# Macaron attention kernel: row-max exchange split into two head groups, exp passes started earlier, gate computation split across two slots

A Trainium2 kernel in raw Bass, reviewed for correctness before it was run.

## The reference

~~~python
import numpy as np
import jax
import jax.numpy as jnp
def _softmax(x, axis=-1):
    return jax.nn.softmax(x, axis=axis)
def _gelu(x):
    return jax.nn.gelu(x, approximate=True)
def _silu(x):
    return jax.nn.silu(x)
def _sigmoid(x):
    return jax.nn.sigmoid(x)
def _layernorm(x, axis=-1, eps=1e-05):
    m = jnp.mean(x, axis=axis, keepdims=True)
    v = jnp.var(x, axis=axis, keepdims=True)
    return (x - m) / jnp.sqrt(v + eps)
def _scatter_add(tgt, idx, src, axis=0):
    return tgt.at[idx].add(src)
def _segment_sum(src, seg, n):
    return jax.ops.segment_sum(src, seg, n)
kernel_name = 'mk_macaron_d1_jaxref_r8_a850a0'
def setup_inputs(seed: int=0):
    np.random.seed(seed)
    _w = jnp.asarray
    def _L0_attn_setup():
        import jax, jax.numpy as jnp
        import numpy as np
        D_MODEL = 128
        NUM_HEADS = 16
        HEAD_DIM = D_MODEL // NUM_HEADS
        ALPHA = 1.0
        key = jax.random.key(seed)
        ks = jax.random.split(key, 9)
        B, T, D = (2, 256, D_MODEL)
        s = 1.0 / np.sqrt(D)
        inp = {'x': jax.random.normal(ks[0], (B, T, D), dtype=jnp.float32), 'Wq': jax.random.uniform(ks[1], (D, D), jnp.float32, -s, s), 'bq': jax.random.uniform(ks[2], (D,), jnp.float32, -s, s), 'Wk': jax.random.uniform(ks[3], (D, D), jnp.float32, -s, s), 'bk': jax.random.uniform(ks[4], (D,), jnp.float32, -s, s), 'Wv': jax.random.uniform(ks[5], (D, D), jnp.float32, -s, s), 'bv': jax.random.uniform(ks[6], (D,), jnp.float32, -s, s), 'Wo': jax.random.uniform(ks[7], (D, D), jnp.float32, -s, s), 'bo': jax.random.uniform(ks[8], (D,), jnp.float32, -s, s)}
        return inp
    _L0_attn_in = _L0_attn_setup()
    def _L0_ffn_setup():
        import jax, jax.numpy as jnp
        import numpy as np
        B, T, D, E, K = (2, 256, 128, 8, 2)
        H = 2 * D
        key = jax.random.key(seed)
        ks = jax.random.split(key, 5)
        s = 0.02
        return {'x': jax.random.normal(ks[0], (B, T, D), jnp.float32), 'Wr': jax.random.normal(ks[1], (D, E), jnp.float32) * s, 'br': jnp.zeros((E,), jnp.float32), 'W1': jax.random.normal(ks[2], (E, D, H), jnp.float32) * s, 'b1': jnp.zeros((E, H), jnp.float32), 'W2': jax.random.normal(ks[3], (E, H, D), jnp.float32) * s, 'b2': jnp.zeros((E, D), jnp.float32)}
    _L0_ffn_in = _L0_ffn_setup()
    _d = {'L0_attn_x': _L0_attn_in['x'], 'L0_attn_Wq': _L0_attn_in['Wq'], 'L0_attn_bq': _L0_attn_in['bq'], 'L0_attn_Wk': _L0_attn_in['Wk'], 'L0_attn_bk': _L0_attn_in['bk'], 'L0_attn_Wv': _L0_attn_in['Wv'], 'L0_attn_bv': _L0_attn_in['bv'], 'L0_attn_Wo': _L0_attn_in['Wo'], 'L0_attn_bo': _L0_attn_in['bo'], 'L0_ffn_Wr': _L0_ffn_in['Wr'], 'L0_ffn_br': _L0_ffn_in['br'], 'L0_ffn_W1': _L0_ffn_in['W1'], 'L0_ffn_b1': _L0_ffn_in['b1'], 'L0_ffn_W2': _L0_ffn_in['W2'], 'L0_ffn_b2': _L0_ffn_in['b2']}
    _x0 = _d['L0_attn_x']
    _d['L0_attn_x'] = jax.random.normal(jax.random.fold_in(jax.random.key(seed), 1), (32, 256, 128), dtype=_x0.dtype)
    del _x0
    return _d
def reference(L0_attn_x, L0_attn_Wq, L0_attn_bq, L0_attn_Wk, L0_attn_bk, L0_attn_Wv, L0_attn_bv, L0_attn_Wo, L0_attn_bo, L0_ffn_Wr, L0_ffn_br, L0_ffn_W1, L0_ffn_b1, L0_ffn_W2, L0_ffn_b2):
    def _L0_attn_ref(x, Wq, bq, Wk, bk, Wv, bv, Wo, bo):
        import jax, jax.numpy as jnp
        import numpy as np
        D_MODEL = 128
        NUM_HEADS = 16
        HEAD_DIM = D_MODEL // NUM_HEADS
        ALPHA = 1.0
        B, T, D = x.shape
        H, hd = (NUM_HEADS, HEAD_DIM)
        def split_heads(y):
            return y.reshape(B, T, H, hd).transpose(0, 2, 1, 3)
        Q = split_heads(x @ Wq.T + bq)
        K = split_heads(x @ Wk.T + bk)
        V = split_heads(x @ Wv.T + bv)
        scores = jnp.einsum('bhid,bhjd->bhij', Q, K) / jnp.sqrt(jnp.float32(hd))
        t = jnp.arange(T)
        delta = t[:, None] - t[None, :]
        causal_mask = delta < 0
        decay = jnp.where(causal_mask, 0.0, -delta.astype(jnp.float32) ** ALPHA)
        scores = jnp.where(causal_mask, -jnp.inf, scores) + decay
        attn = jax.nn.softmax(scores, axis=-1)
        out = jnp.einsum('bhij,bhjd->bhid', attn, V)
        out = out.transpose(0, 2, 1, 3).reshape(B, T, D)
        return out @ Wo.T + bo
    def _L0_ffn_ref(x, Wr, br, W1, b1, W2, b2):
        import jax, jax.numpy as jnp
        import numpy as np
        B, T, D, E, K = (2, 256, 128, 8, 2)
        H = 2 * D
        logits = jnp.einsum('btd,de->bte', x, Wr) + br
        topv, topi = jax.lax.top_k(logits, K)
        sel_mask = jax.nn.one_hot(topi, E, dtype=logits.dtype).sum(-2) > 0
        neg_inf = jnp.finfo(logits.dtype).min
        gates = jax.nn.softmax(jnp.where(sel_mask, logits, neg_inf), axis=-1)
        h = jax.nn.relu(jnp.einsum('btd,edh->bteh', x, W1) + b1)
        out = jnp.einsum('bte,bteh,ehd->btd', gates, h, W2)
        out = out + jnp.einsum('bte,ed->btd', gates, b2)
        return out
    x = L0_attn_x
    x = x + 0.5 * _L0_ffn_ref(_layernorm(x, axis=-1), L0_ffn_Wr, L0_ffn_br, L0_ffn_W1, L0_ffn_b1, L0_ffn_W2, L0_ffn_b2)
    x = x + _L0_attn_ref(_layernorm(x, axis=-1), L0_attn_Wq, L0_attn_bq, L0_attn_Wk, L0_attn_bk, L0_attn_Wv, L0_attn_bv, L0_attn_Wo, L0_attn_bo)
    x = x + 0.5 * _L0_ffn_ref(_layernorm(x, axis=-1), L0_ffn_Wr, L0_ffn_br, L0_ffn_W1, L0_ffn_b1, L0_ffn_W2, L0_ffn_b2)
    return x
_drawn_inputs = setup_inputs
def setup_inputs(seed=0):
    import zlib
    import numpy as np
    out = dict(_drawn_inputs(seed))
    spreads = {'L0_ffn_br': (0.0, 0.1), 'L0_ffn_b1': (0.0, 0.555), 'L0_ffn_b2': (0.0, 0.1)}
    factors = {'L0_attn_bq': 8.0, 'L0_attn_bk': 8.0}
    for name, (base, spread) in spreads.items():
        noise = np.random.default_rng([zlib.crc32(name.encode()), seed]).standard_normal(out[name].shape)
        drawn = base * np.exp(spread * noise) if base else spread * noise
        out[name] = jnp.asarray(drawn.astype(out[name].dtype))
    for name, factor in factors.items():
        out[name] = (out[name] * factor).astype(out[name].dtype)
    return out
~~~

## The kernel before

This version passed the check below.

Parts that the change does not touch are left out, as marked.

~~~python
import concourse.bass as bass
from concourse import mybir
from contextlib import ExitStack
F32 = mybir.dt.float32
F32R = mybir.dt.float32r
BF16 = mybir.dt.bfloat16
ALU = mybir.AluOpType
ACT = mybir.ActivationFunctionType
AX = mybir.AxisListType
P = 128
D = 128
T = 256
B = 32
CH = 512
TT = CH // P
NC = B * T // CH
H, HD = 16, 8
E, HID = 8, 256
EPS = 1e-5
QSCALE = 1.0 / float(HD) ** 0.5
PIECES = 6
ROWS_QK = PIECES * HD
ROWS_A = ROWS_QK + 2
ROWS_M = ROWS_A + 3
MASKED = ((0, 128), (0, 64), (64, 64))
ROWS_B = ROWS_M + 2 * len(MASKED)
HSLOT = 16
LOOP_FROM, LOOP_TO = 2, 14
def call_ff1(k):
    return k if k < 2 else 2 * k - 2
def call_ff2(k):
    return 2 * k + 3 if k < NC - 2 else 16 + k
def steps(c):
    def there(k):
        return 0 <= k < NC
    places = [(k, place) for k in range(19, 32) for place in range(3)]
    exp_at = [places[u * len(places) // (2 * H)] for u in range(2 * H)]
    out = []
    if there(c + 2) and c + 2 >= 2:
        out.append(("load_x", c + 2))
    for k in range(32):
        if k < HSLOT and there(c + 1):
            out.append(("up", 1, c + 1, k))
        if k >= HSLOT and there(c - 1):
            out.append(("up", 2, c - 1, k - HSLOT))
        def score(place):
            if there(c) and k < H and place != 1:
                out.append(("score_max", c, k, place // 2))
            if there(c) and (k, place) in exp_at:
                u = exp_at.index((k, place))
                out.append(("score_exp", c, u // 2, u % 2))
                if u % 8 == 2 and u > 8:
                    out.append(("pv", c, u // 8 - 1))
        down = None
        if k < 2 and there(c - 2):
            down = ("down", 2, c - 2, 14 + k)
        if 2 <= k < 18 and there(c + 1):
            down = ("down", 1, c + 1, k - 2)
        if k >= 18 and there(c - 1):
            down = ("down", 2, c - 1, k - 18)
        score(0)
# ... lines 62 to 69 left out
        if there(c - 1):
# ... lines 71 to 79 left out
                out.append(("ln_stats", 2, c - 1))
            if k == 9:
                out.append(("ln_apply", 2, c - 1))
            if k == 10:
                out.append(("transpose_x", 2, c - 1))
            if k == 11:
                out.append(("route", 2, c - 1))
            if k == 12:
                out.append(("gate", 2, c - 1))
            if k == 14:
                out.append(("transpose_g", 2, c - 1))
            if k == 15:
                out.append(("bias_down", 2, c - 1))
        if there(c) and k == 16:
            out.append(("split_max", c))
        if there(c) and k == 17:
            out.append(("send_max", c))
        if there(c + 1):
            if k == 18:
                out.append(("ln_stats", 0, c + 1))
            if k == 19:
                out.append(("ln_apply", 0, c + 1))
            if k == 20:
                out.append(("transpose_x", 0, c + 1))
            if k == 21:
                out.append(("project_q", c + 1))
# ... lines 106 to 109 left out
        if there(c + 2):
            if k == 24:
                out.append(("ln_stats", 1, c + 2))
            if k == 25:
                out.append(("ln_apply", 1, c + 2))
            if k == 26:
                out.append(("transpose_x", 1, c + 2))
            if k == 27:
                out.append(("route", 1, c + 2))
            if k == 28:
                out.append(("gate", 1, c + 2))
            if k == 30:
                out.append(("transpose_g", 1, c + 2))
            if k == 31:
                out.append(("bias_down", 1, c + 2))
    return out
SHARED = ("normalise", "transpose_o", "project_o", "transpose_x", "route", "gate", "transpose_g",
          "bias_down", "send_max", "project_q", "project_k", "project_v")
SHARED_AT = {s: n for n, s in enumerate(s for c in range(-2, NC + 2) for s in steps(c) if s[0] in SHARED)}
def macaron_kernel(nc, x, wq, bq, wk, bk, wv, bv, wo, bo, wr, br, w1, b1, w2, b2,
                   ident, ident_b, mask, tri, qrows, krows, zq, zk, out):
    x_v = x.rearrange("(c t p) d -> c p t d", t=TT, p=P)
    out_v = out.rearrange("(c t p) d -> c p t d", t=TT, p=P)
    with ExitStack() as ctx:
        def sb(name, shape, dt=F32):
            return ctx.enter_context(nc.sbuf_tensor(name, shape, dt))
        def sem(name):
            return ctx.enter_context(nc.semaphore(name))
# ... lines 138 to 192 left out
        k_f = sb("k_f", [P, CH])
        q_rest = sb("q_rest", [P, CH])
        k_rest = sb("k_rest", [P, CH])
        q_part = sb("q_part", [P, 3, CH], BF16)
        k_part = sb("k_part", [P, 3, CH], BF16)
        q_st = [sb(f"q_st{i}", [P, H // 2, CH], BF16) for i in range(2)]
        k_st = [sb(f"k_st{i}", [P, H // 2, CH], BF16) for i in range(2)]
        v_st = [sb(f"v_st{i}", [P, TT, H, 32]) for i in range(2)]
        mx = sb("mx", [P, TT, H])
        neg_mx = sb("neg_mx", [P, TT, 2, H // 2])
        mx_rest = sb("mx_rest", [P, TT * H])
        mx_part = sb("mx_part", [P, TT, 3, H], BF16)
        mx_t = sb("mx_t", [3 * H, CH], BF16)
        prob = sb("prob", [P, 8, 2, 3, P])
        o_t = sb("o_t", [P, 4, CH])
        o_rec = sb("o_rec", [P, H])
        o_n = sb("o_n", [P, TT, D])
        o_nt = sb("o_nt", [P, CH])
        up_ps = ctx.enter_context(nc.psum_tensor("up_ps", [P, 2, CH], F32))
        down_ps = ctx.enter_context(nc.psum_tensor("down_ps", [P, 2, TT, D], F32))
        score_ps = ctx.enter_context(nc.psum_tensor("score_ps", [P, 2, CH], F32))
        o_ps = ctx.enter_context(nc.psum_tensor("o_ps", [P, CH], F32))
        shared_ps = ctx.enter_context(nc.psum_tensor("shared_ps", [P, CH], F32))
# ... lines 216 to 236 left out
        gates_done = sem("gates_done")
        gate_exp = sem("gate_exp")
        qsplit = sem("qsplit")
        ksplit = sem("ksplit")
        qk_out = sem("qk_out")
        qk_in = sem("qk_in")
        max_filled = sem("max_filled")
        max_taken = sem("max_taken")
        max_step = sem("max_step")
        max_in = sem("max_in")
        exp_filled = sem("exp_filled")
        exp_done = sem("exp_done")
        causal_done = sem("causal_done")
        pv_filled = sem("pv_filled")
        o_copied = sem("o_copied")
        rec_done = sem("rec_done")
        held = sem("held")
        x2_seeded = sem("x2_seeded")
        LOADS = 26
        GATE_STEPS, SPLIT_STEPS, MAX_STEPS = 10, 4, 5
        block = ctx.enter_context(nc.Block())
        class Phase:
            def __init__(self, c, i=None):
                self.c, self.i = c, i
            def count(self, f):
                if self.i is None:
                    return f(0)
                return f(0) + self.i * (f(2) - f(0))
        def phases(eng, body):
            for c in range(-2, LOOP_FROM):
                body(Phase(c))
            with eng.Fori(0, (LOOP_TO - LOOP_FROM) // 2) as i:
                for c in range(LOOP_FROM, LOOP_FROM + 2):
                    body(Phase(c, i))
            for c in range(LOOP_TO, NC + 2):
                body(Phase(c))
        def shared_count(ph, s):
            def f(o):
                at = s[:-1] + (s[-1] + o,) if s[0] in ("transpose_x", "route", "gate", "transpose_g", "bias_down", "transpose_o",
                                                       "project_o", "send_max", "project_q", "project_k",
                                                       "project_v") else (s[0], s[1] + o, s[2])
                return SHARED_AT[at] + 1
            return ph.count(f)
        def call(which, k):
            return call_ff1(k) if which == 1 else call_ff2(k)
        def hold(eng):
            eng.sem_inc(held, 1)
        def ln_count(ph, which, k, per):
            return ph.count(lambda o: per * (k + o if which == 0 else call(which, k + o)))
        @block.sync
        def _(sp):
            for dst, src in ((w1_f[:, :], w1), (w2_sb[:, :, :, :], w2), (b1_sb[:, :], b1), (b2_sb[:, :], b2),
# ... lines 289 to 292 left out
                             (mask_sb[:, :], mask), (tri_sb[:, :, :].rearrange("p e f -> p (e f)"),
                                                       tri.partition_broadcast(P))):
                sp.dma_start(dst, src).then_inc(loaded, 16)
            for st, rows in ((q_st, qrows), (k_st, krows)):
                sp.dma_start(st[0][ROWS_QK:64, :, :], rows).then_inc(loaded, 16)
            for st, rows in ((q_st, qrows), (k_st, krows)):
                for i, a in ((0, 1), (1, 0), (1, 1)):
                    sp.dma_start(st[i][64 * a + ROWS_QK:64 * a + 64, :, :], rows).then_inc(loaded, 16)
            for k in range(2):
                sp.dma_start(x_in[:, k, :, :], x_v[k]).then_inc(x_loaded[k], 16)
            def body(ph):
                for s in steps(ph.c):
                    if s[0] == "load_x":
                        k = s[1]
                        sp.wait_ge(shared_emptied, shared_count(ph, ("bias_down", 1, k - 2)))
                        hold(sp)
                        sp.dma_start(x_in[:, k % 2, :, :], x_v[ph.count(lambda o: k + o)])\
                            .then_inc(x_loaded[k % 2], 16)
                    if s[0] == "store":
                        k = s[1]
                        sp.wait_ge(down_added, ph.count(lambda o: 16 * call_ff2(k + o) + 16))
                        hold(sp)
                        sp.dma_start(out_v[ph.count(lambda o: k + o)], y_out[:, k % 2, :, :])\
                            .then_inc(out_stored[k % 2], 16)
                    if s[0] == "send_max":
                        c = s[1]
                        sp.wait_ge(shared_emptied, shared_count(ph, s))
                        hold(sp)
                        for a in range(2):
                            for piece in range(3):
                                row = 64 * a + ROWS_A + piece
                                src = piece * H + a * (H // 2)
                                sp.dma_start(q_st[c % 2][row:row + 1, :, :], mx_t[src:src + H // 2, :])\
                                    .then_inc(max_in, 16)
                    if s[0] == "project_v":
                        c = s[1]
                        sp.wait_ge(qsplit, ph.count(lambda o: SPLIT_STEPS * (c + o + 1)))
                        hold(sp)
                        for z, part, dup in ((zq, q_part, False), (zk, k_part, True)):
                            if dup:
                                sp.wait_ge(ksplit, ph.count(lambda o: SPLIT_STEPS * (c + o + 1)))
                                hold(sp)
                                src = (part[:, 0:1, :].broadcast_to([P, 3, CH]),
# ... lines 336 to 338 left out
                            for (r0, r1), sr in zip(((0, 3), (3, 5), (5, 6)), src):
                                sp.dma_start(z[c % 2, :, r0:r1, :], sr).then_inc(qk_out, 16)
                        sp.wait_ge(qk_out, ph.count(lambda o: 96 * (c + o + 1)))
                        hold(sp)
                        if c >= 2:
                            sp.wait_ge(exp_filled, ph.count(lambda o: 2 * H * (c + o - 1)))
                            hold(sp)
                        for z, st in ((zq, q_st), (zk, k_st)):
                            zr = z[c % 2].rearrange("(t a d) r n -> a (d r) t n", a=2, d=HD)
                            for a in range(2):
                                sp.dma_start(st[c % 2][64 * a:64 * a + ROWS_QK, :, :], zr[a]).then_inc(qk_in, 16)
            phases(sp, body)
            for k in range(2):
                sp.wait_ge(out_stored[k], 16 * NC // 2)
        @block.gpsimd
        def _(pool):
# ... lines 355 to 410 left out
        def _(act):
            act.wait_ge(loaded, 16 * LOADS)
            act.wait_ge(weights_split, 7)
            def body(ph):
                for s in steps(ph.c):
# ... lines 416 to 436 left out
                    if s[0] == "transpose_x" and s[1] == 0:
                        k = s[2]
                        act.wait_ge(shared_filled, shared_count(ph, s))
                        if k >= 1:
                            act.wait_ge(xsplit, ph.count(lambda o: 2 * (k + o)))
                        nc.scalar.activation(xt[:, :], shared_ps[:, :], ACT.Copy).then_inc(shared_emptied, 1)
                    if s[0] == "transpose_x" and s[1] > 0:
                        which, k = s[1], s[2]
                        n = call(which, k)
                        act.wait_ge(shared_filled, shared_count(ph, s))
                        if n >= 2:
                            act.wait_ge(up_filled, ph.count(lambda o: HSLOT * (call(which, k + o) - 1)))
                        nc.scalar.activation(xf_hi[:, n % 2, :], shared_ps[:, :], ACT.Copy).then_inc(xf_hi_done, 1)
                    if s[0] == "route":
                        act.wait_ge(shared_filled, shared_count(ph, s))
                        nc.scalar.activation(logit_t[:, :], shared_ps[0:E, :], ACT.Identity, bias=br_sb[:, 0:1])\
                            .then_inc(shared_emptied, 1)
                    if s[0] == "gate":
                        which, k = s[1], s[2]
                        act.wait_ge(gate_step, ph.count(lambda o: GATE_STEPS * call(which, k + o) + 2))
                        nc.scalar.activation(expd[:, :, :], below[:, :, :], ACT.Exp).then_inc(gate_exp, 1)
                    if s[0] == "transpose_g":
                        act.wait_ge(shared_filled, shared_count(ph, s))
                        nc.scalar.activation(gates_t[:, :], shared_ps[0:E, :], ACT.Copy).then_inc(shared_emptied, 1)
                    if s[0] == "project_q":
                        c = s[1]
                        act.wait_ge(shared_filled, shared_count(ph, s))
                        if c >= 1:
                            act.wait_ge(qsplit, ph.count(lambda o: SPLIT_STEPS * (c + o)))
                        nc.scalar.activation(q_f[:, :], shared_ps[:, :], ACT.Identity, bias=bqs_sb[:, 0:1],
                                             scale=QSCALE).then_inc(shared_emptied, 1)
                    if s[0] == "project_k":
                        c = s[1]
                        act.wait_ge(shared_filled, shared_count(ph, s))
                        if c >= 1:
                            act.wait_ge(ksplit, ph.count(lambda o: SPLIT_STEPS * (c + o)))
                        nc.scalar.activation(k_f[:, :], shared_ps[:, :], ACT.Identity, bias=bk_sb[:, 0:1])\
                            .then_inc(shared_emptied, 1)
                    if s[0] == "send_max":
                        c = s[1]
                        act.wait_ge(shared_filled, shared_count(ph, s))
                        if c >= 1:
                            act.wait_ge(max_in, ph.count(lambda o: 96 * (c + o)))
                        nc.scalar.activation(mx_t[:, :], shared_bf[0:3 * H, 0:CH], ACT.Copy)\
                            .then_inc(shared_emptied, 1)
                    if s[0] == "transpose_o":
                        act.wait_ge(shared_filled, shared_count(ph, s))
                        nc.scalar.activation(o_nt[:, :], shared_ps[:, :], ACT.Copy).then_inc(shared_emptied, 1)
            phases(act, body)
        @block.vector
        def _(dve):
            dve.wait_ge(loaded, 16 * LOADS)
            w1_hi_f, w1_hi_r = w1_hi[:, :].bitcast(F32), w1_hi[:, :]
# ... lines 490 to 492 left out
            nc.vector.tensor_copy(wqk_hi[:, :, :], wqk_f[:, :, :]).then_inc(weights_split, 1)
            nc.vector.tensor_scalar(bqs_sb[:, :], bq_sb[:, :], QSCALE, None, ALU.mult).then_inc(weights_split, 1)
            dve.wait_ge(rows_cleared, 2)
            nc.vector.tensor_copy(wr_hi[:, 0:E], wr_f[:, :]).then_inc(weights_split, 1)
            dve.wait_ge(weights_split, 4)
            nc.vector.tensor_tensor(wr_lo[:, 0:E], wr_f[:, :], wr_hi[:, 0:E].bitcast(F32), ALU.subtract)\
                .then_inc(weights_split, 1)
            nc.vector.tensor_tensor(w1_lo[:, :], w1_f[:, :], w1_hi_f, ALU.subtract).then_inc(weights_split, 1)
            nc.vector.tensor_tensor(wqk_lo[:, :, :], wqk_f[:, :, :], wqk_hi[:, :, :].bitcast(F32), ALU.subtract)\
                .then_inc(weights_split, 1)
            def body(ph):
                for s in steps(ph.c):
# ... lines 505 to 565 left out
                    if s[0] == "transpose_x" and s[1] > 0:
                        which, k = s[1], s[2]
                        n = call(which, k)
                        dve.wait_ge(xf_hi_done, ph.count(lambda o: call(which, k + o) + 1))
                        nc.vector.tensor_tensor(xf_lo[:, n % 2, :], shared_ps[:, :], xf_hi[:, n % 2, :].bitcast(F32),
                                                ALU.subtract).then_inc(shared_emptied, 1)
                    if s[0] == "gate":
                        which, k = s[1], s[2]
                        n = call(which, k)
                        def step(j):
                            dve.wait_ge(gate_step, ph.count(lambda o: GATE_STEPS * call(which, k + o) + j))
                        dve.wait_ge(shared_filled, shared_count(ph, s))
                        if n >= 1:
                            dve.wait_ge(gate_exp, ph.count(lambda o: call(which, k + o)))
                        nc.vector.tensor_copy(logit[:, :, :], shared_ps[:, 0:TT * E].rearrange("p (t e) -> p t e", e=E))\
                            .then_inc(shared_emptied, 1)
                        dve.wait_ge(shared_emptied, shared_count(ph, s))
                        nc.vector.tensor_reduce(out=top[:, :], in_=logit[:, :, :], op=ALU.max, axis=AX.X)\
                            .then_inc(gate_step, 1)
                        step(1)
                        nc.vector.tensor_tensor(below[:, :, :], logit[:, :, :],
                                                top[:, :].unsqueeze(2).broadcast_to([P, TT, E]), ALU.subtract)\
                            .then_inc(gate_step, 1)
                        other = logit[:, :, :].unsqueeze(2).broadcast_to([P, TT, E, E])
                        own = logit[:, :, :].unsqueeze(3).broadcast_to([P, TT, E, E])
                        nc.vector.tensor_tensor(beats[:, :, :, :], other, own, ALU.is_gt).then_inc(gate_step, 1)
                        nc.vector.tensor_tensor(ties[:, :, :, :], other, own, ALU.is_equal).then_inc(gate_step, 1)
                        step(4)
                        nc.vector.tensor_tensor(ties[:, :, :, :], ties[:, :, :, :],
                                                tri_sb[:, :, :].unsqueeze(1).broadcast_to([P, TT, E, E]), ALU.mult)\
                            .then_inc(gate_step, 1)
                        step(5)
                        nc.vector.tensor_tensor(beats[:, :, :, :], beats[:, :, :, :], ties[:, :, :, :], ALU.add)\
                            .then_inc(gate_step, 1)
                        step(6)
                        nc.vector.tensor_reduce(out=rank[:, :, :], in_=beats[:, :, :, :], op=ALU.add, axis=AX.X)\
                            .then_inc(gate_step, 1)
                        step(7)
                        dve.wait_ge(gate_exp, ph.count(lambda o: call(which, k + o) + 1))
                        nc.vector.scalar_tensor_tensor(out=chosen[:, :, :], in0=rank[:, :, :], scalar=1.5,
                                                       in1=expd[:, :, :], op0=ALU.is_lt, op1=ALU.mult)\
                            .then_inc(gate_step, 1)
                        step(8)
                        nc.vector.tensor_reduce(out=gsum[:, :], in_=chosen[:, :, :], op=ALU.add, axis=AX.X)\
                            .then_inc(gate_step, 1)
                        step(9)
                        nc.vector.reciprocal(grec[:, :], gsum[:, :]).then_inc(gate_step, 1)
                        step(10)
                        nc.vector.scalar_tensor_tensor(out=gates[:, n % 2, :, :], in0=chosen[:, :, :], scalar=0.5,
                                                       in1=grec[:, :].unsqueeze(2).broadcast_to([P, TT, E]),
                                                       op0=ALU.mult, op1=ALU.mult).then_inc(gates_done, 1)
                    if s[0] == "bias_down":
                        which, k = s[1], s[2]
                        res, acc = (x_in, x1) if which == 1 else (x2, y_out)
                        dve.wait_ge(shared_filled, shared_count(ph, s))
                        if which == 1 and k >= 2:
                            dve.wait_ge(x2_seeded, ph.count(lambda o: k + o - 1))
# ... lines 623 to 627 left out
                    if s[0] == "project_q":
                        c = s[1]
                        def step(j):
                            dve.wait_ge(qsplit, ph.count(lambda o: SPLIT_STEPS * (c + o) + j))
                        dve.wait_ge(shared_emptied, shared_count(ph, s))
                        if c >= 1:
                            dve.wait_ge(qk_out, ph.count(lambda o: 96 * (c + o)))
# ... lines 635 to 643 left out
                    if s[0] == "project_v":
                        c = s[1]
                        dve.wait_ge(shared_filled, shared_count(ph, s))
                        if c == 0:
                            dve.wait_ge(cleared, 2)
# ... lines 649 to 651 left out
                            last = nc.vector.tensor_tensor(
                                v_st[c % 2][:, tt, :, 0:HD],
                                shared_ps[:, tt * D:(tt + 1) * D].rearrange("p (h d) -> p h d", d=HD),
                                bv_bc[:, :].rearrange("p (h d) -> p h d", d=HD), ALU.add)
                        last.then_inc(shared_emptied, 1)
                    if s[0] == "score_max":
                        c, h, b = s[1:]
                        dve.wait_ge(max_filled, ph.count(lambda o: 2 * H * (c + o) + 2 * h + b + 1))
                        if c >= 1 and h == 0 and b == 0:
                            dve.wait_ge(max_step, ph.count(lambda o: MAX_STEPS * (c + o - 1) + 1))
                        if c + h >= 1:
                            dve.wait_ge(max_taken, ph.count(lambda o: 2 * H * (c + o) + 2 * h + b - 1))
                        hold(dve)
                        for i, cols in ((0, slice(0, P)), (1, slice(P, 3 * P))):
                            width = cols.stop - cols.start
                            last = nc.vector.tensor_tensor_reduce(
                                out=score_junk[:, b, cols], in0=score_ps[:, b, cols], in1=mask_sb[:, 2 * P - width:],
                                scale=1.0, scalar=-3e38, op0=ALU.add, op1=ALU.max,
                                accum_out=mx[:, 2 * b + i, h:h + 1])
                        last.then_inc(max_taken, 1)
                    if s[0] == "split_max":
                        c = s[1]
                        def step(j):
                            dve.wait_ge(max_step, ph.count(lambda o: MAX_STEPS * (c + o) + j))
                        dve.wait_ge(max_taken, ph.count(lambda o: 2 * H * (c + o + 1)))
                        flat = neg_mx[:, :, :, :].rearrange("p t a h -> p t (a h)")
                        rest = mx_rest[:, :].rearrange("p (t h) -> p t h", h=H)
                        nc.vector.tensor_scalar(neg_mx[:, :, :, :],
                                                mx[:, :, :].rearrange("p t (h a) -> p t a h", a=2), -1.0, None,
                                                ALU.mult).then_inc(max_step, 1)
                        step(1)
                        if c >= 1:
                            dve.wait_ge(shared_filled, shared_count(ph, ("send_max", c - 1)))
                        nc.vector.tensor_copy(mx_part[:, :, 0, :], flat).then_inc(max_step, 1)
                        step(2)
                        nc.vector.tensor_tensor(rest, flat, mx_part[:, :, 0, :], ALU.subtract).then_inc(max_step, 1)
                        step(3)
                        nc.vector.tensor_copy(mx_part[:, :, 1, :], rest).then_inc(max_step, 1)
                        step(4)
                        nc.vector.tensor_tensor(mx_part[:, :, 2, :], rest, mx_part[:, :, 1, :], ALU.subtract)\
                            .then_inc(max_step, 1)
                    if s[0] == "normalise":
                        c, tt = s[1], s[2]
                        dve.wait_ge(shared_filled, shared_count(ph, s))
                        if tt == 0 and c >= 1:
                            dve.wait_ge(shared_filled, shared_count(ph, ("transpose_o", c - 1)))
                        o = shared_ps[:, :].rearrange("p (h w) -> p h w", w=32)
                        nc.vector.reciprocal(o_rec[:, :].unsqueeze(2), o[:, :, HD:HD + 1]).then_inc(rec_done, 1)
                        dve.wait_ge(rec_done, ph.count(lambda q: TT * (c + q) + tt + 1))
# ... lines 701 to 703 left out
                    if s[0] == "project_o":
                        c = s[1]
                        dve.wait_ge(shared_filled, shared_count(ph, s))
                        dve.wait_ge(x2_seeded, ph.count(lambda o: c + o + 1))
                        nc.vector.tensor_tensor(x2[:, c % 2, :, :], shared_ps[:, :].rearrange("p (t d) -> p t d", d=D),
# ... lines 709 to 711 left out
        def _(pe):
            pe.wait_ge(loaded, 16 * LOADS)
            pe.wait_ge(weights_split, 7)
            mm, tr = nc.tensor.matmul, nc.tensor.transpose
            def three(out, hi, lo, x_hi, x_lo):
# ... lines 717 to 719 left out
            def body(ph):
                for s in steps(ph.c):
                    if s[0] in SHARED and SHARED_AT[s] > 0:
                        pe.wait_ge(shared_emptied, shared_count(ph, s) - 1)
                    if s[0] == "up":
                        which, k, t = s[1:]
# ... lines 726 to 765 left out
                    if s[0] == "transpose_g":
# ... lines 767 to 770 left out
                        for tt in range(TT):
                            last = tr(shared_ps[0:E, tt * P:(tt + 1) * P], gates[:, n % 2, tt, :], id_f[:, :])
                        last.then_inc(shared_filled, 1)
                    if s[0] == "bias_down":
                        for tt in range(TT):
                            last = mm(shared_ps[:, tt * D:(tt + 1) * D], gates_t[:, tt * P:(tt + 1) * P], b2_sb[:, :],
                                      start=True, stop=True)
                        last.then_inc(shared_filled, 1)
                    if s[0] in ("project_q", "project_k"):
                        c, j = s[1], int(s[0] == "project_k")
                        pe.wait_ge(xsplit, ph.count(lambda o: 2 * (c + o) + 2))
                        three(shared_ps[:, :], wqk_hi[:, j, :], wqk_lo[:, j, :], xa_hi[:, :], xa_lo[:, :])\
                            .then_inc(shared_filled, 1)
                    if s[0] == "project_v":
                        for tt in range(TT):
                            last = mm(shared_ps[:, tt * D:(tt + 1) * D], xt[:, tt * P:(tt + 1) * P], wv_sb[:, :],
                                      start=True, stop=True)
                        last.then_inc(shared_filled, 1)
                    if s[0] == "score_max":
                        c, h, b = s[1:]
                        if h == 0:
                            if b == 0:
                                pe.wait_ge(qk_in, ph.count(lambda o: 64 * (c + o + 1)))
                            if c >= 1:
                                pe.wait_ge(exp_done, ph.count(lambda o: 2 * H * (c + o) - 1 + b))
                        else:
                            pe.wait_ge(max_taken, ph.count(lambda o: 2 * H * (c + o) + 2 * h + b - 1))
                        rows = slice(64 * (h % 2), 64 * (h % 2) + ROWS_A)
                        q, k = q_st[c % 2], k_st[c % 2]
                        for i, cols in ((0, slice(0, P)), (1, slice(P, 3 * P))):
                            i0 = b * T + i * P
                            last = mm(score_ps[:, b, cols], q[rows, h // 2, i0:i0 + P],
                                      k[rows, h // 2, b * T:i0 + P], start=True, stop=True)
                        last.then_inc(max_filled, 1)
                    if s[0] == "send_max":
                        c = s[1]
                        pe.wait_ge(max_step, ph.count(lambda o: MAX_STEPS * (c + o + 1)))
                        hold(pe)
                        for tt in range(TT):
                            last = tr(shared_bf[0:3 * H, tt * P:(tt + 1) * P], mx_part[:, tt, :, :], id_b[:, :])
                        last.then_inc(shared_filled, 1)
                    if s[0] == "score_exp":
                        c, h, b = s[1:]
                        if h == 0:
                            if b == 0:
                                pe.wait_ge(max_in, ph.count(lambda o: 96 * (c + o + 1)))
                                pe.wait_ge(max_taken, ph.count(lambda o: 2 * H * (c + o + 1)))
                        else:
                            pe.wait_ge(exp_done, ph.count(lambda o: 2 * H * (c + o) + 2 * h + b - 1))
                        rows = slice(64 * (h % 2), 64 * (h % 2) + ROWS_B)
                        q, k = q_st[c % 2], k_st[c % 2]
                        for j, cols in ((0, slice(0, 2 * P)), (1, slice(2 * P, 3 * P))):
                            j0 = b * T + j * P
                            last = mm(score_ps[:, b, cols], k[rows, h // 2, j0:j0 + P],
                                      q[rows, h // 2, j0:(b + 1) * T], start=True, stop=True)
                        last.then_inc(exp_filled, 1)
                    if s[0] == "pv":
                        c, g = s[1], s[2]
                        pe.wait_ge(causal_done, ph.count(lambda o: 2 * H * (c + o) + 8 * g + 8))
                        if 4 * c + g >= 1:
                            pe.wait_ge(o_copied, ph.count(lambda o: 4 * (c + o) + g))
                        for b in range(2):
                            for j in range(2):
# ... lines 834 to 839 left out
                    if s[0] == "normalise":
                        c, tt = s[1], s[2]
                        if tt == 0:
                            pe.wait_ge(o_copied, ph.count(lambda o: 4 * (c + o) + 4))
                        for g in range(4):
                            last = tr(shared_ps[:, g * P:(g + 1) * P], o_t[:, g, tt * P:(tt + 1) * P], id_f[:, :])
                        last.then_inc(shared_filled, 1)
                    if s[0] == "transpose_o":
                        for tt in range(TT):
                            last = tr(shared_ps[:, tt * P:(tt + 1) * P], o_n[:, tt, :], id_f[:, :])
                        last.then_inc(shared_filled, 1)
                    if s[0] == "project_o":
                        for tt in range(TT):
# ... lines 853 to 856 left out
def kernel(L0_attn_x, L0_attn_Wq, L0_attn_bq, L0_attn_Wk, L0_attn_bk, L0_attn_Wv, L0_attn_bv, L0_attn_Wo,
# ... lines 858 to 880 left out
    pos = np.tile(np.arange(T, dtype=np.float32), 2)
# ... lines 882 to 892 left out
    for name, arr in a.items():
        arrays[name + "_dram"] = arr
        args.append(nc.dram_tensor(name + "_dram", arr.shape, mybir.dt.from_np(arr.dtype), kind="ExternalInput").ap())
    for name in ("zq", "zk"):
        args.append(nc.dram_tensor(name, [2, P, PIECES, CH], BF16, kind="Internal").ap())
    args.append(nc.dram_tensor("out_dram", [B * T, D], F32, kind="ExternalOutput").ap())
# ... lines 899 to 902 left out
~~~

## The change

The row maxima used as softmax shifts are now negated, split into bf16 pieces, transposed and sent to `q_st` in two halves of eight heads. The first half travels while the second half of the scores is still being reduced. The exp passes can then start at slot 16 instead of 19 and spread over 16 slots at two per slot, with the PV matmuls shifted to match. The long gating sequence on the vector engine is cut into `gate` and `gate_end`, so other vector work can run between the two parts.

~~~diff
--- before.py
+++ after.py
@@ -32,9 +32,9 @@
     return 2 * k + 3 if k < NC - 2 else 16 + k
 def steps(c):
     def there(k):
         return 0 <= k < NC
-    places = [(k, place) for k in range(19, 32) for place in range(3)]
+    places = [(k, place) for k in range(16, 32) for place in range(3)]
     exp_at = [places[u * len(places) // (2 * H)] for u in range(2 * H)]
     out = []
     if there(c + 2) and c + 2 >= 2:
         out.append(("load_x", c + 2))
@@ -48,9 +48,9 @@
                 out.append(("score_max", c, k, place // 2))
             if there(c) and (k, place) in exp_at:
                 u = exp_at.index((k, place))
                 out.append(("score_exp", c, u // 2, u % 2))
-                if u % 8 == 2 and u > 8:
+                if u % 8 == 4 and u > 8:
                     out.append(("pv", c, u // 8 - 1))
         down = None
         if k < 2 and there(c - 2):
             down = ("down", 2, c - 2, 14 + k)
@@ -85,16 +85,18 @@
             if k == 11:
                 out.append(("route", 2, c - 1))
             if k == 12:
                 out.append(("gate", 2, c - 1))
+            if k == 13:
+                out.append(("gate_end", 2, c - 1))
             if k == 14:
                 out.append(("transpose_g", 2, c - 1))
             if k == 15:
                 out.append(("bias_down", 2, c - 1))
-        if there(c) and k == 16:
-            out.append(("split_max", c))
-        if there(c) and k == 17:
-            out.append(("send_max", c))
+        if there(c) and k in (8, 16):
+            out.append(("split_max", c, k // 16))
+        if there(c) and k in (9, 17):
+            out.append(("send_max", c, k // 16))
         if there(c + 1):
             if k == 18:
                 out.append(("ln_stats", 0, c + 1))
             if k == 19:
@@ -117,8 +119,10 @@
             if k == 27:
                 out.append(("route", 1, c + 2))
             if k == 28:
                 out.append(("gate", 1, c + 2))
+            if k == 29:
+                out.append(("gate_end", 1, c + 2))
             if k == 30:
                 out.append(("transpose_g", 1, c + 2))
             if k == 31:
                 out.append(("bias_down", 1, c + 2))
@@ -198,12 +202,12 @@
         q_st = [sb(f"q_st{i}", [P, H // 2, CH], BF16) for i in range(2)]
         k_st = [sb(f"k_st{i}", [P, H // 2, CH], BF16) for i in range(2)]
         v_st = [sb(f"v_st{i}", [P, TT, H, 32]) for i in range(2)]
         mx = sb("mx", [P, TT, H])
-        neg_mx = sb("neg_mx", [P, TT, 2, H // 2])
-        mx_rest = sb("mx_rest", [P, TT * H])
-        mx_part = sb("mx_part", [P, TT, 3, H], BF16)
-        mx_t = sb("mx_t", [3 * H, CH], BF16)
+        neg_mx = sb("neg_mx", [P, TT, 2, 2, H // 4])
+        mx_rest = sb("mx_rest", [P, 2, TT, H // 2])
+        mx_part = sb("mx_part", [P, TT, 2, 3, H // 2], BF16)
+        mx_t = sb("mx_t", [3 * H // 2, 2, CH], BF16)
         prob = sb("prob", [P, 8, 2, 3, P])
         o_t = sb("o_t", [P, 4, CH])
         o_rec = sb("o_rec", [P, H])
         o_n = sb("o_n", [P, TT, D])
@@ -242,9 +246,9 @@
         qk_in = sem("qk_in")
         max_filled = sem("max_filled")
         max_taken = sem("max_taken")
         max_step = sem("max_step")
-        max_in = sem("max_in")
+        max_in = [sem(f"max_in{g}") for g in range(2)]
         exp_filled = sem("exp_filled")
         exp_done = sem("exp_done")
         causal_done = sem("causal_done")
         pv_filled = sem("pv_filled")
@@ -252,9 +256,9 @@
         rec_done = sem("rec_done")
         held = sem("held")
         x2_seeded = sem("x2_seeded")
         LOADS = 26
-        GATE_STEPS, SPLIT_STEPS, MAX_STEPS = 10, 4, 5
+        GATE_STEPS, SPLIT_STEPS, MAX_STEPS = 10, 4, 10
         block = ctx.enter_context(nc.Block())
         class Phase:
             def __init__(self, c, i=None):
                 self.c, self.i = c, i
@@ -272,9 +276,9 @@
                 body(Phase(c))
         def shared_count(ph, s):
             def f(o):
                 at = s[:-1] + (s[-1] + o,) if s[0] in ("transpose_x", "route", "gate", "transpose_g", "bias_down", "transpose_o",
-                                                       "project_o", "send_max", "project_q", "project_k",
+                                                       "project_o", "project_q", "project_k",
                                                        "project_v") else (s[0], s[1] + o, s[2])
                 return SHARED_AT[at] + 1
             return ph.count(f)
         def call(which, k):
@@ -314,17 +318,18 @@
                         hold(sp)
                         sp.dma_start(out_v[ph.count(lambda o: k + o)], y_out[:, k % 2, :, :])\
                             .then_inc(out_stored[k % 2], 16)
                     if s[0] == "send_max":
-                        c = s[1]
+                        c, g = s[1:]
                         sp.wait_ge(shared_emptied, shared_count(ph, s))
                         hold(sp)
+                        n = H // 4
                         for a in range(2):
                             for piece in range(3):
                                 row = 64 * a + ROWS_A + piece
-                                src = piece * H + a * (H // 2)
-                                sp.dma_start(q_st[c % 2][row:row + 1, :, :], mx_t[src:src + H // 2, :])\
-                                    .then_inc(max_in, 16)
+                                src = (2 * piece + a) * n
+                                sp.dma_start(q_st[c % 2][row:row + 1, g * n:(g + 1) * n, :], mx_t[src:src + n, g, :])\
+                                    .then_inc(max_in[g], 16)
                     if s[0] == "project_v":
                         c = s[1]
                         sp.wait_ge(qsplit, ph.count(lambda o: SPLIT_STEPS * (c + o + 1)))
                         hold(sp)
@@ -472,13 +477,13 @@
                             act.wait_ge(ksplit, ph.count(lambda o: SPLIT_STEPS * (c + o)))
                         nc.scalar.activation(k_f[:, :], shared_ps[:, :], ACT.Identity, bias=bk_sb[:, 0:1])\
                             .then_inc(shared_emptied, 1)
                     if s[0] == "send_max":
-                        c = s[1]
+                        c, g = s[1:]
                         act.wait_ge(shared_filled, shared_count(ph, s))
                         if c >= 1:
-                            act.wait_ge(max_in, ph.count(lambda o: 96 * (c + o)))
-                        nc.scalar.activation(mx_t[:, :], shared_bf[0:3 * H, 0:CH], ACT.Copy)\
+                            act.wait_ge(max_in[g], ph.count(lambda o: 96 * (c + o)))
+                        nc.scalar.activation(mx_t[:, g, :], shared_bf[0:3 * H // 2, 0:CH], ACT.Copy)\
                             .then_inc(shared_emptied, 1)
                     if s[0] == "transpose_o":
                         act.wait_ge(shared_filled, shared_count(ph, s))
                         nc.scalar.activation(o_nt[:, :], shared_ps[:, :], ACT.Copy).then_inc(shared_emptied, 1)
@@ -593,8 +598,13 @@
                         step(4)
                         nc.vector.tensor_tensor(ties[:, :, :, :], ties[:, :, :, :],
                                                 tri_sb[:, :, :].unsqueeze(1).broadcast_to([P, TT, E, E]), ALU.mult)\
                             .then_inc(gate_step, 1)
+                    if s[0] == "gate_end":
+                        which, k = s[1], s[2]
+                        n = call(which, k)
+                        def step(j):
+                            dve.wait_ge(gate_step, ph.count(lambda o: GATE_STEPS * call(which, k + o) + j))
                         step(5)
                         nc.vector.tensor_tensor(beats[:, :, :, :], beats[:, :, :, :], ties[:, :, :, :], ALU.add)\
                             .then_inc(gate_step, 1)
                         step(6)
@@ -657,9 +667,9 @@
                     if s[0] == "score_max":
                         c, h, b = s[1:]
                         dve.wait_ge(max_filled, ph.count(lambda o: 2 * H * (c + o) + 2 * h + b + 1))
                         if c >= 1 and h == 0 and b == 0:
-                            dve.wait_ge(max_step, ph.count(lambda o: MAX_STEPS * (c + o - 1) + 1))
+                            dve.wait_ge(max_step, ph.count(lambda o: MAX_STEPS * (c + o - 1) + MAX_STEPS // 2 + 1))
                         if c + h >= 1:
                             dve.wait_ge(max_taken, ph.count(lambda o: 2 * H * (c + o) + 2 * h + b - 1))
                         hold(dve)
                         for i, cols in ((0, slice(0, P)), (1, slice(P, 3 * P))):
@@ -669,27 +679,28 @@
                                 scale=1.0, scalar=-3e38, op0=ALU.add, op1=ALU.max,
                                 accum_out=mx[:, 2 * b + i, h:h + 1])
                         last.then_inc(max_taken, 1)
                     if s[0] == "split_max":
-                        c = s[1]
+                        c, g = s[1:]
                         def step(j):
-                            dve.wait_ge(max_step, ph.count(lambda o: MAX_STEPS * (c + o) + j))
-                        dve.wait_ge(max_taken, ph.count(lambda o: 2 * H * (c + o + 1)))
-                        flat = neg_mx[:, :, :, :].rearrange("p t a h -> p t (a h)")
-                        rest = mx_rest[:, :].rearrange("p (t h) -> p t h", h=H)
-                        nc.vector.tensor_scalar(neg_mx[:, :, :, :],
-                                                mx[:, :, :].rearrange("p t (h a) -> p t a h", a=2), -1.0, None,
+                            dve.wait_ge(max_step, ph.count(lambda o: MAX_STEPS * (c + o) + MAX_STEPS // 2 * g + j))
+                        dve.wait_ge(max_taken, ph.count(lambda o: 2 * H * (c + o) + H * (g + 1)))
+                        flat = neg_mx[:, :, g, :, :].rearrange("p t a h -> p t (a h)")
+                        rest = mx_rest[:, g, :, :]
+                        nc.vector.tensor_scalar(neg_mx[:, :, g, :, :],
+                                                mx[:, :, g * H // 2:(g + 1) * H // 2].rearrange(
+                                                    "p t (h a) -> p t a h", a=2), -1.0, None,
                                                 ALU.mult).then_inc(max_step, 1)
                         step(1)
                         if c >= 1:
-                            dve.wait_ge(shared_filled, shared_count(ph, ("send_max", c - 1)))
-                        nc.vector.tensor_copy(mx_part[:, :, 0, :], flat).then_inc(max_step, 1)
+                            dve.wait_ge(shared_filled, shared_count(ph, ("send_max", c - 1, g)))
+                        nc.vector.tensor_copy(mx_part[:, :, g, 0, :], flat).then_inc(max_step, 1)
                         step(2)
-                        nc.vector.tensor_tensor(rest, flat, mx_part[:, :, 0, :], ALU.subtract).then_inc(max_step, 1)
+                        nc.vector.tensor_tensor(rest, flat, mx_part[:, :, g, 0, :], ALU.subtract).then_inc(max_step, 1)
                         step(3)
-                        nc.vector.tensor_copy(mx_part[:, :, 1, :], rest).then_inc(max_step, 1)
+                        nc.vector.tensor_copy(mx_part[:, :, g, 1, :], rest).then_inc(max_step, 1)
                         step(4)
-                        nc.vector.tensor_tensor(mx_part[:, :, 2, :], rest, mx_part[:, :, 1, :], ALU.subtract)\
+                        nc.vector.tensor_tensor(mx_part[:, :, g, 2, :], rest, mx_part[:, :, g, 1, :], ALU.subtract)\
                             .then_inc(max_step, 1)
                     if s[0] == "normalise":
                         c, tt = s[1], s[2]
                         dve.wait_ge(shared_filled, shared_count(ph, s))
@@ -802,19 +813,21 @@
                             last = mm(score_ps[:, b, cols], q[rows, h // 2, i0:i0 + P],
                                       k[rows, h // 2, b * T:i0 + P], start=True, stop=True)
                         last.then_inc(max_filled, 1)
                     if s[0] == "send_max":
-                        c = s[1]
-                        pe.wait_ge(max_step, ph.count(lambda o: MAX_STEPS * (c + o + 1)))
+                        c, g = s[1:]
+                        pe.wait_ge(max_step, ph.count(lambda o: MAX_STEPS * (c + o) + MAX_STEPS // 2 * (g + 1)))
                         hold(pe)
                         for tt in range(TT):
-                            last = tr(shared_bf[0:3 * H, tt * P:(tt + 1) * P], mx_part[:, tt, :, :], id_b[:, :])
+                            last = tr(shared_bf[0:3 * H // 2, tt * P:(tt + 1) * P], mx_part[:, tt, g, :, :],
+                                      id_b[:, :])
                         last.then_inc(shared_filled, 1)
                     if s[0] == "score_exp":
                         c, h, b = s[1:]
+                        if h % (H // 2) == 0 and b == 0:
+                            pe.wait_ge(max_in[h // (H // 2)], ph.count(lambda o: 96 * (c + o + 1)))
                         if h == 0:
                             if b == 0:
-                                pe.wait_ge(max_in, ph.count(lambda o: 96 * (c + o + 1)))
                                 pe.wait_ge(max_taken, ph.count(lambda o: 2 * H * (c + o + 1)))
                         else:
                             pe.wait_ge(exp_done, ph.count(lambda o: 2 * H * (c + o) + 2 * h + b - 1))
                         rows = slice(64 * (h % 2), 64 * (h % 2) + ROWS_B)
~~~

## The check

The check is the build for the chip, then a run in the instruction-level simulator with its race detector on. The run must end, and the outputs must be finite and agree with the reference within bounds. The ways it can end:

A. it passes
B. a data race: two accesses to the same memory (SBUF, PSUM or DRAM) that nothing orders, a PSUM bank conflict among them
C. a semaphore race: a wait that different increments can meet, or an increment or clear that is not ordered with a wait and can change what the wait sees
D. deadlock or hang: instructions wait on each other for ever, whether the build finds the cycle, the simulator stops, or the run times out
E. NaN or inf turns up in an output or on the way
F. wrong values: finite, but they differ from the reference by more than the check allows
G. a read of memory that was never written or still holds another tile's data, or an access out of bounds
H. the build refuses the kernel: no space, an operand or instruction that the hardware rules do not allow, or a check of the builder such as low-precision accumulation
I. the chip stops the program with an error

## The review, before the run

**Schedule.**
- `places` now has 48 entries, so `u*48//32` puts exp units 0, 1 at k=16 and units 30, 31 at k=31, all distinct.
- `score_max` stays at k<16, so the two score passes do not interleave.
- `u % 8 == 4 and u > 8` fires at u=12, 20, 28, giving pv groups 0, 1, 2 once each, as before. Group 3 must come from an unchanged elided line.
- `prob` has eight head slots. Unit 16 reuses group 0's slots and pv 0 precedes it; unit 24 reuses group 1's and pv 1 is at u=20.

**Index mapping.**
- Head = 8g+2h'+a.
- `mx[:, :, g*H//2:(g+1)*H//2]` takes columns 8g to 8g+7 and splits them `(h a)`.
- The transpose of `mx_part[:, tt, g, :, :]` gives row 8·piece+4a+h'. The DMA source `(2 * piece + a) * n` with n=4 equals 8·piece+4a.
- The destination `g*n:(g+1)*n` is h//2 in 4g..4g+3 on half a. Correct, and all 24 rows are written before they are read.

**`max_step`.** Each split gives five increments, ten per chunk. `step(j)` waits 10c+5g+j and the PE waits 10c+5(g+1). The next chunk's first `score_max` waits 10(c-1)+6, when the second split has read `mx`; the first split read it earlier. Consistent.

**`max_taken`.** Split g waits 32c+16(g+1). Eight heads times two batches is 16. Head 8 has already been issued by then, but it writes other columns of `mx`.

**`max_in[g]`.** Six DMAs of 16 give 96 per chunk and group. ACT waits 96c before overwriting `mx_t[:, g, :]`. The PE waits 96(c+1) at h=0 for group 0 and at h=8 for group 1. Later heads follow in PE order. Only one batch per semaphore is ever in flight.

**`q_st` reuse.**
- The group 0 DMA now runs while `score_max` reads the same buffer. `score_max` stops at `ROWS_A`=50 and the DMA writes rows 50..52 of each half, so the partitions are disjoint.
- The group 1 DMA overlaps the exp passes of heads 0..7, which read middle indices 0..3 while it writes 4..7.
- Readers from chunk c-2 are closed by the `exp_filled` wait in `project_v`.

**`mx_part`, `mx_rest`, `neg_mx`.** Each group has its own bytes. The wait on `("send_max", c - 1, g)` covers the PE read. It also covers the last `mx_rest` read, because the PE had waited for that split's fifth step.

**Shared PSUM bank.**
- Both `send_max` entries appear in `SHARED_AT`. Each has one PE fill and one ACT empty, and the PE still waits for count-1.
- `shared_count` now shifts `s[1]` and keeps g. Positions are linear from step 1 on, including `c-1` at the loop's first trip.

**`score_ps`.** The first exp unit still waits for `max_taken` 32(c+1). Bank 1 follows in PE order.

**Gate split.**
- `gate` ends with increment 5 and `gate_end` begins with `step(5)`. The total stays ten.
- `gate_end` is at k=13 and 29; `transpose_g` is at 14 and 30. No other gate falls between.
- `gates[:, n % 2]` is written later than before. Its previous user's down steps end at k=1 or k=17.

**Deadlock.** All engines walk one `steps` order. Every changed wait names an earlier step, or an earlier stage of the same step. The PE at exp unit 0 needs only `send_max` group 0 from k=9 and the maxima from k=15.

**Space and operands.** `mx_t` grows from 1 to 2 KiB per partition and the total is not visible. The skill's SBUF page puts usable space near 208 KiB, so 1 KiB is a small risk. The new transposes and DMAs have the old forms with smaller extents.

**Numerics.** The same three-piece split of the same maxima.

Least trusted place: the concurrent traffic on `q_st` and `mx_part`, which is safe by disjoint rows and bytes rather than by a wait, together with elided users of `prob`.

A 86%, B 4%, C 1%, D 2%, E 0.5%, F 2%, G 1%, H 3%, I 0.5%.

Forecast: A

## The result

The version passed the check.

## Which parts matter

Each of these was run through the same check:

- the change without its part at lines 318 to 480 (from `c = s[1]`) of the kernel before: was refused by the build ("AssertionError: in_.size() = 8192, out.size() = 4096 in_.shape = (8, 2, 512), out.shape = (1, 8, 512) /   line 290, in macaron_kernel: @block.sync /   line 354, in _: phases(sp, body)")
- the change without its part at lines 597 to 680 (from `step(5)`) of the kernel before: was refused by the build ("ValueError: Input dims and shape must have the same length. input_dims = [["p"], ["t"], ["a"], ["h"]], input_shape = [128, 4, 2, 2, 4] /   line 491, in macaron_kernel: @block.vector /   line 715, in _: phases(dve, body)")
- the change without its part at lines 684 to 816 (from `dve.wait_ge(shared_filled, shared_count(ph, ("send_max", c - 1)))`) of the kernel before: was refused by the build ("AssertionError: tensor_copy free size mismatch: AP[0] has 96 elements per partition, AP[1] has 32 elements per partition /   line 491, in macaron_kernel: @block.vector /   line 721, in _: phases(dve, body)")

## Why

The pass settles that no race, stall, bad value or build refusal was found in this build and simulated run. The three runs with a part left out were all refused by the build over shapes. They show that the new layouts of `mx_t`, `neg_mx` and `mx_part` do not build with the old code at the users where the build stopped. They test none of the orderings below, which rest on the printed code.

**Group 1's rows of `q_st`.** The second batch of DMAs writes middle indices 4..7 of rows 50..52 in each half while the PE runs exp passes.
- Heads 0..7 read indices 0..3, so they never touch those bytes.
- Heads 8..15 are held by `pe.wait_ge(max_in[h // (H // 2)], ...)`, taken under `if h % (H // 2) == 0 and b == 0`.
- Had the wait stayed under `if h == 0`, nothing shown would order head 8's read after the DMA (not run).

**Group 0's rows of `q_st`.** These land while later `score_max` matmuls read the same tensor. Two things keep them apart.
- `score_max` reads only `ROWS_A` = 50 rows of each half.
- Split 0 waits `max_taken` at 32c+16, so heads 0..7 are finished. Heads 8..15 read indices 4..7, and group 0 writes 0..3.

**`shared_count`.** The key is now `("send_max", c, g)`, and the loop's offset must move `c`.
- Taking `"send_max"` out of the name list sends it to `(s[0], s[1] + o, s[2])`.
- Left in the list, the offset would be added to g. At `f(2)` the key would have group 2 or 3, which is not in `SHARED_AT`, and tracing would stop on a missing key (not run).

**`max_step`.** Each split increments five times, so `MAX_STEPS` is 10.
- The DVE waits 10c+5g+j and the PE waits 10c+5(g+1).
- A group offset of anything but 5 would let the PE transpose before the third piece was written, or hold it for increments of a later split (not run).

**Row order.** The transpose lays rows as 8·piece + 4a + h'. The DMA reads from `src = (2 * piece + a) * n` with n = 4, which is the same order. The old formula for `src` on the new layout would, except for piece 0 with a = 0, pick rows of another piece or run past the 24 rows (not run).

**Reuse of the split buffers.**
- `mx_part` is rewritten only after `shared_filled` for `("send_max", c - 1, g)`.
- The same wait closes the last read of `mx_rest`, because the PE had waited for the fifth step.
- `neg_mx` is rewritten before that wait. Its last reader is the subtract that makes the third increment, and the earlier trip's `step(3)` already held the DVE for it.
- `mx_t[:, g, :]` is rewritten after `max_in[g]` reaches 96c.

**Gate.** `gate` makes increments 1 to 5 and `gate_end` makes the rest, ten per call as before. The halves sit at slots 12 and 13, or 28 and 29, so two calls never mix. `gate_end` is rightly absent from `SHARED`, because it uses no shared bank.

**`pv`.** Units 12, 20 and 28 give groups 0, 1 and 2 once each. Group 0 comes before unit 16 and group 1 before unit 24, which is where their `prob` slots come round again if heads take the eight slots in turn; the code that writes `prob` is left out above.

**Not settled.** The code for pv group 3, the ACT side of the exp passes and the causal step is left out above. Whether the new schedule is faster is not shown.

## On a chip

The pass does not measure the chip's timing, and nothing shown ran there. The Trainium skill's page "DMA: Bandwidth & Descriptors" says only the full count means that the data has landed, and that on the sync path engines a copy does not use are credited at once. The code asks for the whole 96 of a six-DMA batch, with one semaphore per group and one batch in flight on each, which fits that rule.

## The review in hindsight

The forecast was right. What decided it was working the changed counts with numbers: five `max_step` increments per split, 96 per `max_in[g]`, 32c+16(g+1) on `max_taken`. The other deciding step was checking `q_st` by rows and middle indices instead of looking only for a wait.

There is one omission. Under the heading "`mx_part`, `mx_rest`, `neg_mx`" the only order given is the wait on `("send_max", c - 1, g)`. In the code that wait comes after the `tensor_scalar` that rewrites `neg_mx`, so it cannot protect that buffer. What protects it is `step(3)` of the same group in the earlier chunk, which the review does not name.

The `q_st` point was also understated. Group 0's DMA is apart from the running `score_max` by middle index as well as by partition, so that place was safer than "Least trusted place" suggests. The small space risk that the review left open is closed by the build.

## What to carry to other kernels

When one transfer is split into two groups, follow each count through every engine: increments per group, the offset in each waiter, and the key or index that a loop shifts. Place a wait for the second group's full count before its first reader on each engine that reads it, and check by row and index that earlier readers never touch its bytes. When several buffers are reused together, find for each its own last readers and a wait on them that comes before the rewrite. A build refusal over shapes with a part left out shows that shapes are coupled, and says nothing about ordering.
